# A change to a kernel

A Trainium2 kernel in raw Bass. Each change is traced through the code before it is run; then its result is given, and at the end why.

## The inputs

From the reference program:

~~~python
kernel_name = 'mk_adaln_d1_jaxref_r8_c58ec4'
~~~

The reference program's inputs, by name, type and shape:

~~~text
L0_attn_x: float32 [8, 512, 128]
L0_attn_wq: float32 [1024, 128]
L0_attn_wk: float32 [1024, 128]
L0_attn_wv: float32 [1024, 128]
L0_attn_wo: float32 [128, 1024]
L0_ffn_g_shared: float32 [128]
L0_ffn_W1_s: float32 [2, 128, 512]
L0_ffn_b1_s: float32 [2, 512]
L0_ffn_W2_s: float32 [2, 512, 128]
L0_ffn_b2_s: float32 [2, 128]
L0_ffn_g_routed: float32 [128]
L0_ffn_W1_r: float32 [8, 128, 512]
L0_ffn_b1_r: float32 [8, 512]
L0_ffn_W2_r: float32 [8, 512, 128]
L0_ffn_b2_r: float32 [8, 128]
L0_ffn_centroids: float32 [128, 8]
L0_c: float32 [8, 128]
L0_wmod: float32 [128, 768]
~~~

## The kernel

This version passes the check below. Parts that the changes do not touch are left out, as marked.

~~~python
from contextlib import ExitStack
import concourse.bass as bass
from concourse import mybir
F32 = mybir.dt.float32
F32R = mybir.dt.float32r
ACT = mybir.ActivationFunctionType
ALU = mybir.AluOpType
AX = mybir.AxisListType
ds = bass.ds
P = 128
BATCH, SEQ, C = 8, 512, 128
HEADS, DH = 16, 64
CHUNKS = HEADS
GT = SEQ // HEADS
NPOS = GT * CHUNKS
QUADS = BATCH * SEQ // P
GQ = P // GT
QB = SEQ // P
IT = NPOS // P
KQ = GQ * IT
PAIR = 2
KN = PAIR * KQ
GN = PAIR * GQ
E_S, E_R, HID = 2, 8, 512
E = E_S + E_R
HT = HID // P
EPS_LN = 1e-5
EPS_RMS = float(2.0 ** -23)
NEG = -1.0
TOPK = 2
RING_S, RING_T, RING_P = 2, 2, 4
STEPS = QUADS // PAIR
Q_AT, K_AT, V_AT = (0, 7), (3, 11), 2
Y_AT = 8
RING_G, RING_O = 4, 3
class Count:
    def __init__(self, eng, n):
        self.eng, self.n = eng, n
    def __call__(self, sem, per, count):
        if isinstance(self.n, int):
            if self.n * per + count > 0:
                self.eng.wait_ge(sem, self.n * per + count)
        else:
            self.eng.wait_ge(sem, self.n * per + count)
def chain(eng, sem):
    seen = [0]
    def link(ins):
        seen[0] += 1
        ins.then_inc(sem, 1)
        eng.wait_ge(sem, seen[0])
    return link
def prepare(nc, t, dram):
    with ExitStack() as ctx:
        sem = lambda name: ctx.enter_context(nc.semaphore(name))
        sb = lambda name, shape, dt=F32: ctx.enter_context(nc.sbuf_tensor(name, shape, dt))
        loaded_x, loaded_c, loaded_w = sem("loaded_x"), sem("loaded_c"), sem("loaded_w")
        ident_ready, exp_c, silu_ready, modT_done, modB_done = map(
            sem, ("ident_ready", "exp_c", "silu_ready", "modT_done", "modB_done"))
        modB_copied, var_ready, std_ready, z_ready, zT_done, hT_ready = map(
            sem, ("modB_copied", "var_ready", "std_ready", "z_ready", "zT_done", "hT_ready"))
        dchain, achain, pchain = sem("dve_chain_a"), sem("act_chain_a"), sem("pool_chain_a")
        cT, sc, ec = sb("cT", [P, BATCH]), sb("sc", [P, BATCH]), sb("ec", [P, BATCH])
        scB = sb("scB", [P, BATCH, P])
        wmod = sb("wmod", [P, 6 * C])
        z = sb("z", [P, 2, QB, C])
        gsign = sb("gsign", [P, BATCH, C])
        pmod = ctx.enter_context(nc.psum_tensor("pmod", [P, 2, 512], F32))
        pT = ctx.enter_context(nc.psum_tensor("pT", [P, 2, 512], F32))
        pm = ctx.enter_context(nc.psum_tensor("pm", [P, 2, BATCH], F32))
        block = ctx.enter_context(nc.Block())
        @block.sync
        def _(sp):
            sp.dma_start(cT[:], dram["cT"]).then_inc(loaded_c, 16)
            sp.dma_start(wmod[:], dram["wmod"]).then_inc(loaded_c, 16)
            sp.dma_start(t["x"][:], dram["x"].rearrange("(q p) c -> p q c", p=P)).then_inc(loaded_x, 16)
            for name in ("wq", "wk", "wv", "wo"):
                sp.dma_start(t[name][:], dram[name + "T"]).then_inc(loaded_w, 16)
            sp.wait_ge(loaded_w, 4 * 16)
            sp.wait_ge(loaded_x, 16)
        @block.gpsimd
        def _(pool):
            link = chain(pool, pchain)
            link(pool.memset(t["ident"][:], 0.0))
            pool.affine_select(out=t["ident"][:], in_=t["ident"][:], compare_op=ALU.not_equal, fill=1.0,
                               base=0, pattern=[[-1, P]], channel_multiplier=1).then_inc(ident_ready, 1)
            link(pool.memset(t["hT"][:, QUADS:QUADS + 2, :], 0.0))
        @block.scalar
        def _(act):
            act.wait_ge(loaded_c, 32)
            act.activation(ec[:], cT[:], ACT.Exp, scale=NEG).then_inc(exp_c, 1)
            for b in range(BATCH):
                act.wait_ge(modB_done, b + 1)
                act.activation(t["modB"][:, :, b, :], pmod[:, b % 2, :].rearrange("p (k c) -> p k c", c=C),
                               ACT.Copy).then_inc(modB_copied, 1)
            act.wait_ge(var_ready, 1)
            act.activation(t["rstd"][:], t["var"][:], ACT.Sqrt).then_inc(std_ready, 1)
        @block.tensor
        def _(pe):
            pe.wait_ge(silu_ready, 1)
            for k in range(2):
                mm = pe.matmul(pm[:, k, :], wmod[:, k * C:(k + 1) * C], sc[:], start=True, stop=True)
            mm.then_inc(modT_done, 1)
            pe.wait_ge(silu_ready, 2)
            for b in range(BATCH):
                if b >= 2:
                    pe.wait_ge(modB_copied, b - 1)
                pe.matmul(pmod[:, b % 2, :], scB[:, b, :], wmod[:, 2 * C:6 * C], start=True,
                          stop=True).then_inc(modB_done, 1)
            pe.wait_ge(ident_ready, 1)
            for b in range(BATCH):
                pe.wait_ge(z_ready, b + 1)
                if b >= 2:
                    pe.wait_ge(hT_ready, b - 1)
                for q in range(QB):
                    mm = pe.transpose(pT[:, b % 2, q * P:(q + 1) * P], z[:, b % 2, q, :], t["ident"][:])
                mm.then_inc(zT_done, 1)
        @block.vector
        def _(dve):
            link = chain(dve, dchain)
            dve.wait_ge(exp_c, 1)
            link(dve.tensor_scalar(ec[:], ec[:], 1.0, None, ALU.add))
            link(dve.reciprocal(ec[:], ec[:]))
            dve.tensor_tensor(sc[:], ec[:], cT[:], ALU.mult).then_inc(silu_ready, 1)
            dve.wait_ge(silu_ready, 1)
            dve.tensor_copy(scB[:], sc[:].unsqueeze(2).to_broadcast([P, BATCH, P])).then_inc(silu_ready, 1)
            dve.wait_ge(loaded_x, 16)
            layernorm_stats(dve, link, t)
            dve.tensor_scalar(t["var"][:], t["var"][:], EPS_LN, None, ALU.add).then_inc(var_ready, 1)
            dve.wait_ge(modT_done, 1)
            link(dve.tensor_copy(t["saT"][:], pm[:, 0, :]))
            link(dve.tensor_scalar(t["caT"][:], pm[:, 1, :], 1.0, None, ALU.add))
            dve.wait_ge(std_ready, 1)
            link(dve.reciprocal(t["rstd"][:], t["rstd"][:]))
            for b in range(BATCH + 1):
                if b < BATCH:
                    if b >= 2:
                        dve.wait_ge(zT_done, b - 1)
                    for q in range(QB):
                        k = b * QB + q
                        ins = dve.tensor_scalar(z[:, b % 2, q, :], t["x"][:, k, :], t["mean"][:, k:k + 1],
                                                t["rstd"][:, k:k + 1], ALU.subtract, ALU.mult)
                    ins.then_inc(z_ready, 1)
                if b >= 1:
                    dve.wait_ge(zT_done, b)
                    dve.tensor_scalar(t["hT"][:, (b - 1) * QB:b * QB, :].rearrange("p q c -> p (q c)"),
                                      pT[:, (b - 1) % 2, :], t["caT"][:, b - 1:b], t["saT"][:, b - 1:b],
                                      ALU.mult, ALU.add).then_inc(hT_ready, 1)
            dve.wait_ge(loaded_w, 4 * 16)
            link(dve.tensor_scalar(t["wq"][:], t["wq"][:], float(DH) ** -0.5, None, ALU.mult))
            dve.wait_ge(modB_copied, BATCH)
            for k in (0, 3):
                g = t["modB"][:, k, :, :]
                link(dve.tensor_scalar(gsign[:], g, 0.0, 2.0, ALU.is_ge, ALU.mult))
                link(dve.tensor_scalar(gsign[:], gsign[:], -1.0, None, ALU.add))
                link(dve.tensor_tensor(g, g, gsign[:], ALU.mult))
                link(dve.tensor_scalar(g, g, 0.25, None, ALU.max))
                link(dve.tensor_tensor(g, g, gsign[:], ALU.mult))
            link(dve.tensor_scalar(t["modB"][:, 2, :, :], t["modB"][:, 2, :, :], 1.0, None, ALU.add))
def layernorm_stats(dve, link, t):
    st = t["stats"]
    for q in range(QUADS):
        ins = dve.bn_stats(st[:, q, :], t["x"][:, q, :])
    link(ins)
    me, m2e, mo, m2o = (st[:, :, k] for k in (1, 2, 4, 5))
    link(dve.tensor_tensor(t["mean"][:], me, mo, ALU.add))
    link(dve.tensor_tensor(t["var"][:], me, mo, ALU.subtract))
    link(dve.tensor_scalar(t["mean"][:], t["mean"][:], 0.5, None, ALU.mult))
    link(dve.scalar_tensor_tensor(out=t["var"][:], in0=t["var"][:], scalar=C / 4.0, in1=t["var"][:],
                                  op0=ALU.mult, op1=ALU.mult))
    link(dve.tensor_tensor(t["var"][:], t["var"][:], m2e, ALU.add))
    link(dve.tensor_tensor(t["var"][:], t["var"][:], m2o, ALU.add))
    link(dve.tensor_scalar(t["var"][:], t["var"][:], 1.0 / C, None, ALU.mult))
def attend(nc, t):
    with ExitStack() as ctx:
        sem = lambda name: ctx.enter_context(nc.semaphore(name))
        sb = lambda name, shape, dt=F32: ctx.enter_context(nc.sbuf_tensor(name, shape, dt))
        psum = lambda name, n: ctx.enter_context(nc.psum_tensor(name, [P, n, 512], F32))
        hq_ready, y_done, y_out = sem("hq_ready"), sem("y_done"), sem("y_out")
        q_done, k_done, v_done = sem("q_done"), sem("k_done"), sem("v_done")
        q_hi, k_hi, v_hi, ol_out = sem("q_hi"), sem("k_hi"), sem("v_hi"), sem("ol_out")
        q_lo, k_lo, v_lo = sem("q_lo"), sem("k_lo"), sem("v_lo")
        pv_done, o_out = sem("pv_done"), sem("o_out")
        s_done, max_done, exp_done, rden_done, p_scaled, t_done, t_hi, t_lo = map(
            sem, ("s_done", "max_done", "exp_done", "rden_done", "p_scaled", "t_done", "t_hi", "t_lo"))
        pool_turn = sem("pool_turn")
        hq = sb("hq", [P, 2, P])
        Q = sb("Q", [P, 2, GQ, NPOS], F32R)
        KH = sb("KH", [P, 2, GQ, NPOS], F32R)
        KL = sb("KL", [P, 2, GQ, NPOS], F32R)
        V = sb("V", [P, 2, GQ, IT, 2, DH], F32R)
        prob = sb("prob", [P, RING_P, NPOS])
        PH = sb("PH", [P, 2, IT, NPOS], F32R)
        PL = sb("PL", [P, 2, IT, NPOS], F32R)
        OL = sb("OL", [DH, NPOS])
        O = sb("O", [P, CHUNKS // 2, P])
        nmax, den, rden = (sb(name, [P, RING_P]) for name in ("nmax", "den", "rden"))
        ps_s, ps_t, ps_o, ps_qk, ps_v, ps_y = (
            psum("ps_s", RING_S), psum("ps_t", RING_T), psum("ps_o", 1), psum("ps_qk", 1), psum("ps_v", 1),
            psum("ps_y", 1))
        hT, ident = t["hT"], t["ident"]
        def within(n, per, index):
            return not isinstance(n, int) or 0 <= n * per + index < STEPS * per
        def project(pe, n, k):
            cnt, g, kq = Count(pe, n), k // IT, k % KQ
            nxt, slot = 1 - (g // GQ) % 2, g % GQ
            if kq in Q_AT + K_AT:
                isq = kq in Q_AT
                half = (Q_AT if isq else K_AT).index(kq)
                f = 2 * (k // KQ) + half
                if isq:
                    cnt(k_lo, 4 * PAIR, 2 * (f + 2))
                else:
                    cnt(q_lo, 2 * PAIR, f + 3)
                if isq and half == 0:
                    cnt(hq_ready, PAIR, k // KQ + 2)
                w = t["wq"] if isq else t["wk"]
                for c in range(4):
                    pair = 4 * half + c
                    mm = pe.matmul(ps_qk[:, 0, c * P:(c + 1) * P], w[:, pair * P:(pair + 1) * P], hq[:, nxt, :],
                                   start=True, stop=True)
                mm.then_inc(q_done if isq else k_done, 1)
            if k % IT == V_AT:
                cnt(v_lo, GN, g + GQ)
                wv = t["wv"][:].rearrange("p (a c d) -> p c a d", c=4, d=DH)
                for c in range(4):
                    mm = pe.matmul(ps_v[c * GT:(c + 1) * GT, 0, 0:IT * DH],
                                   hq[:, nxt, slot * GT:(slot + 1) * GT], wv[:, c], start=True, stop=True,
                                   tile_position=(0, c * GT))
                mm.then_inc(v_done, 1)
        def pe_tile(pe, n, k):
            cnt, g, i = Count(pe, n), k // IT, k % IT
            if within(n, KN, k):
                par, slot = (g // GQ) % 2, g % GQ
                if k % KQ == 0:
                    cnt(q_lo, 2 * PAIR, 2 * (k // KQ) + 2)
                    cnt(k_lo, 4 * PAIR, 4 * (k // KQ) + 4)
                cnt(exp_done, KN, k - RING_S + 1)
                for part in (KH, KL):
                    mm = pe.matmul(ps_s[:, k % RING_S, :], Q[:, par, slot, i * P:(i + 1) * P],
                                   part[:, par, slot, :], start=(part is KH), stop=(part is KL))
                mm.then_inc(s_done, 1)
                project(pe, n, k)
            kt = k - 2
            if within(n, KN, kt):
                cnt(p_scaled, KN, kt + 1)
                cnt(t_lo, KN, kt - RING_T + 1)
                for a in range(IT):
                    mm = pe.transpose(ps_t[:, kt % RING_T, a * P:(a + 1) * P],
                                      prob[:, kt % RING_P, a * P:(a + 1) * P], ident[:])
                mm.then_inc(t_done, 1)
            if i in (3, 0):
                gt, a0 = (g - 1, 0) if i == 3 else (g - 2, 2)
                if within(n, GN, gt):
                    if a0 == 0:
                        cnt(t_lo, KN, IT * (gt + 1))
                        cnt(v_lo, GN, gt + 1)
                        cnt(o_out, GN, gt)
                    par, slot = (gt // GQ) % 2, gt % GQ
                    for a in (a0, a0 + 1):
                        for part in (PH, PL):
                            mm = pe.matmul(ps_o[:, 0, :], V[:, par, slot, a].rearrange("p h d -> p (h d)"),
                                           part[:, gt % 2, a, :], start=(a == 0 and part is PH),
                                           stop=(a == IT - 1 and part is PL))
                    if a0:
                        mm.then_inc(pv_done, 1)
            qt = k // KQ - 1
            if k % KQ == Y_AT and within(n, PAIR, qt):
                cnt(o_out, GN, GQ * (qt + 1))
                cnt(y_out, PAIR, qt)
                for c in range(CHUNKS // 2):
                    mm = pe.matmul(ps_y[:, 0, 0:C], O[:, c, :], t["wo"][:, c * C:(c + 1) * C], start=(c == 0),
                                   stop=(c == CHUNKS // 2 - 1))
                mm.then_inc(y_done, 1)
        def by_group(rows):
            return ps_qk[rows, 0, :].rearrange("p (c g t) -> p c g t", c=4, g=GQ)
        def into_groups(buf, rows, par, half, odd):
            v = buf[rows, par, :, :].rearrange("p g (c o t) -> p o c g t", o=2, t=GT)
            return v[:, odd, 4 * half:4 * half + 4]
        HALF = (slice(0, DH), slice(DH, P))
        def act_project(act, n, k):
            cnt, g, kq = Count(act, n), k // IT, k % KQ
            nxt, slot = 1 - (g // GQ) % 2, g % GQ
            if kq in Q_AT:
                half = Q_AT.index(kq)
                cnt(q_done, 2 * PAIR, 2 * (k // KQ) + half + 3)
                for odd in range(2):
                    ins = act.activation(into_groups(Q, HALF[0], nxt, half, odd), by_group(HALF[odd]), ACT.Copy)
                ins.then_inc(q_hi, 1)
            for odd in range(2):
                if kq - odd in K_AT:
                    half = K_AT.index(kq - odd)
                    cnt(k_done, 2 * PAIR, 2 * (k // KQ) + half + 3)
                    for rows in HALF:
                        ins = act.activation(into_groups(KH, rows, nxt, half, odd), by_group(HALF[odd]), ACT.Copy)
                    ins.then_inc(k_hi, 1)
            if k % IT == V_AT:
                cnt(v_done, GN, g + GQ + 1)
                cnt(pv_done, GN, g - GQ + 1)
                act.activation(V[:, nxt, slot, :, 0, :], ps_v[:, 0, 0:IT * DH].rearrange("p (a d) -> p a d", d=DH),
                               ACT.Copy).then_inc(v_hi, 1)
        def act_tile(act, n, k):
            cnt, g, i = Count(act, n), k // IT, k % IT
            if within(n, KN, k):
                cnt(max_done, KN, k + 1)
                cnt(t_done, KN, k - RING_P + 1)
                r = k % RING_P
                act.activation(prob[:, r, :], ps_s[:, k % RING_S, :], ACT.Exp, bias=nmax[:, r:r + 1],
                               accum_out=den[:, r:r + 1]).then_inc(exp_done, 1)
                act_project(act, n, k)
            kt = k - 2
            if within(n, KN, kt):
                gt, it = kt // IT, kt % IT
                cnt(t_done, KN, kt + 1)
                if it == 0:
                    cnt(pv_done, GN, gt - 1)
                act.activation(PH[:, gt % 2, :, it * P:(it + 1) * P],
                               ps_t[:, kt % RING_T, :].rearrange("p (a q) -> p a q", a=IT),
                               ACT.Copy).then_inc(t_hi, 1)
            gt = g - 2
            if i == 1 and within(n, GN, gt):
                cnt(pv_done, GN, gt + 1)
                act.activation(OL[:], ps_o[HALF[1], 0, :], ACT.Copy).then_inc(ol_out, 1)
        def dve_project(dve, n, k):
            cnt, g, kq = Count(dve, n), k // IT, k % KQ
            nxt, slot = 1 - (g // GQ) % 2, g % GQ
            if kq in Q_AT:
                half = Q_AT.index(kq)
                cnt(q_hi, 2 * PAIR, 2 * (k // KQ) + half + 3)
                for odd in range(2):
                    ins = dve.tensor_tensor(into_groups(Q, HALF[1], nxt, half, odd), by_group(HALF[odd]),
                                            into_groups(Q, HALF[0], nxt, half, odd), ALU.subtract)
                ins.then_inc(q_lo, 1)
            for odd in range(2):
                if kq - odd in K_AT:
                    half = K_AT.index(kq - odd)
                    cnt(k_hi, 4 * PAIR, 2 * (2 * (k // KQ) + half + 2) + odd + 1)
                    for rows in HALF:
                        ins = dve.tensor_tensor(into_groups(KL, rows, nxt, half, odd), by_group(HALF[odd]),
                                                into_groups(KH, rows, nxt, half, odd), ALU.subtract)
                    ins.then_inc(k_lo, 1)
            if k % IT == V_AT:
                cnt(v_hi, GN, g + GQ + 1)
                dve.tensor_tensor(V[:, nxt, slot, :, 1, :], ps_v[:, 0, 0:IT * DH].rearrange("p (a d) -> p a d", d=DH),
                                  V[:, nxt, slot, :, 0, :], ALU.subtract).then_inc(v_lo, 1)
        def dve_tile(dve, n, k):
            cnt, g, i = Count(dve, n), k // IT, k % IT
            if within(n, KN, k):
                cnt(s_done, KN, k + 1)
                dve.tensor_reduce(nmax[:, k % RING_P:k % RING_P + 1], ps_s[:, k % RING_S, :], AX.X, ALU.max,
                                  negate=True).then_inc(max_done, 1)
            gt = g - 2
            if i == 2 and within(n, GN, gt):
                slot = gt % GQ
                cnt(ol_out, GN, gt + 1)
                if slot == 0:
                    cnt(y_done, PAIR, gt // GQ)
                for odd in range(2):
                    v = "p (c o t) -> p o c t"
                    ins = dve.tensor_tensor(O[HALF[odd], :, slot * GT:(slot + 1) * GT],
                                            ps_o[HALF[0], 0, :].rearrange(v, o=2, t=GT)[:, odd],
                                            OL[:].rearrange(v, o=2, t=GT)[:, odd], ALU.add)
                ins.then_inc(o_out, 1)
            kt = k - 3
            if within(n, KN, kt):
                gt, it = kt // IT, kt % IT
                cnt(t_hi, KN, kt + 1)
                dve.tensor_tensor(PL[:, gt % 2, :, it * P:(it + 1) * P],
                                  ps_t[:, kt % RING_T, :].rearrange("p (a q) -> p a q", a=IT),
                                  PH[:, gt % 2, :, it * P:(it + 1) * P], ALU.subtract).then_inc(t_lo, 1)
            if within(n, KN, k):
                r = k % RING_P
                cnt(exp_done, KN, k + 1)
                dve.reciprocal(rden[:, r:r + 1], den[:, r:r + 1]).then_inc(rden_done, 1)
            if within(n, KN, k - 1):
                dve_project(dve, n, k - 1)
            qt = k // KQ - 1
            if k % KQ == Y_AT + 1 and within(n, PAIR, qt):
                cnt(y_done, PAIR, qt + 1)
                dve.tensor_copy(hT[:, ds(n * PAIR + qt, 1), :].rearrange("p q c -> p (q c)"),
                                ps_y[:, 0, 0:C]).then_inc(y_out, 1)
        def pool_tile(pool, n, k):
            cnt, r = Count(pool, n), k % RING_P
            cnt(rden_done, KN, k + 1)
            pool.sem_inc(pool_turn, 1)
            pool.tensor_scalar(prob[:, r, :], prob[:, r, :], rden[:, r:r + 1], 1.0, ALU.mult,
                               ALU.mult).then_inc(p_scaled, 1)
            if k % KQ == 1:
                quad = k // KQ
                cnt(v_done, GN, GQ * (quad + 1))
                pool.tensor_copy(hq[:, quad, :], hT[:, ds(n * PAIR + quad + 2, 1), :].rearrange("p q c -> p (q c)")
                                 ).then_inc(hq_ready, 1)
        def steps(eng, tile):
            for k in range(KN):
                tile(eng, 0, k)
            with eng.Fori(1, STEPS) as n:
                for k in range(KN):
                    tile(eng, n, k)
        block = ctx.enter_context(nc.Block())
        @block.tensor
        def _(pe):
            for k in range(KQ, KN):
                project(pe, -1, k)
            steps(pe, pe_tile)
            for k in range(Y_AT + 2):
                pe_tile(pe, STEPS, k)
        @block.scalar
        def _(act):
            for k in range(KQ, KN):
                act_project(act, -1, k)
            steps(act, act_tile)
            for k in range(Y_AT + 2):
                act_tile(act, STEPS, k)
        @block.vector
        def _(dve):
            for k in range(KQ, KN):
                dve_project(dve, -1, k)
            steps(dve, dve_tile)
            for k in range(Y_AT + 2):
                dve_tile(dve, STEPS, k)
        @block.gpsimd
        def _(pool):
            for quad in range(2):
                pool.tensor_copy(hq[:, quad, :], hT[:, quad, :]).then_inc(hq_ready, 1)
            steps(pool, pool_tile)
def route(nc, t, dram):
    with ExitStack() as ctx:
        sem = lambda name: ctx.enter_context(nc.semaphore(name))
        sb = lambda name, shape, dt=F32: ctx.enter_context(nc.sbuf_tensor(name, shape, dt))
        (w1_loaded, w_loaded, lower_ready, var_ready, std_ready, u_ready, ms_ready, mse_ready, rms_ready, un_ready,
         tr_done, uT_ready, unT_ready, logit_done, logit_ready, expl) = map(
            sem, ("w1_loaded", "w_loaded", "lower_ready", "var_ready2", "std_ready2", "u_ready", "ms_ready", "mse_ready",
                  "rms_ready", "un_ready", "tr_done", "uT_ready", "unT_ready", "logit_done", "logit_ready", "expl"))
        dchain, pchain = sem("dve_chain_c"), sem("pool_chain_c")
        z = sb("z2", [P, 2, QB, C])
        sq = sb("sq", [P, 2, C])
        un = sb("un", [P, 2, QB, C])
        ms, rr = sb("ms", [P, QUADS]), sb("rr", [P, QUADS])
        uT = sb("uT", [P, 2, 512])
        logit = sb("logit", [P, QUADS, E_R])
        lower = sb("lower", [P, E_R, E_R])
        gt_, eq = sb("gt_", [P, QUADS, E_R, E_R]), sb("eq", [P, QUADS, E_R, E_R])
        rank, ssum = sb("rank", [P, QUADS, E_R]), sb("ssum", [P, QUADS])
        p_u = ctx.enter_context(nc.psum_tensor("p_u", [P, 2, 512], F32))
        p_n = ctx.enter_context(nc.psum_tensor("p_n", [P, 2, 512], F32))
        p_l = ctx.enter_context(nc.psum_tensor("p_l", [P, 2, 512], F32))
        block = ctx.enter_context(nc.Block())
        x, y = t["x"], t["hT"]
        @block.sync
        def _(sp):
            for name in ("cent", "g2"):
                sp.dma_start(t[name][:], dram[name]).then_inc(w_loaded, 16)
            for e in range(E_S):
                sp.dma_start(t["w1"][:, e, :], dram["w1s"][e]).then_inc(w1_loaded, 16)
                sp.dma_start(t["w2"][:, e, :, :], dram["w2s"][e].rearrange("(h p) c -> p h c", p=P)).then_inc(w_loaded, 16)
            for e in range(E_R):
                sp.dma_start(t["w1"][:, E_S + e, :], dram["w1r"][e]).then_inc(w1_loaded, 16)
                sp.dma_start(t["w2"][:, E_S + e, :, :], dram["w2r"][e].rearrange("(h p) c -> p h c", p=P)).then_inc(w_loaded, 16)
            sp.dma_start(t["b1"][:, 0:E_S * HT], dram["b1s"]).then_inc(w_loaded, 16)
            sp.dma_start(t["b1"][:, E_S * HT:], dram["b1r"]).then_inc(w_loaded, 16)
            sp.dma_start(t["b2"][0:E_S, :], dram["b2s"]).then_inc(w_loaded, 16)
            sp.dma_start(t["b2"][E_S:E, :], dram["b2r"]).then_inc(w_loaded, 16)
            sp.wait_ge(w_loaded, 16 * (6 + E))
        @block.gpsimd
        def _(pool):
            link = chain(pool, pchain)
            link(pool.memset(lower[:], 1.0))
            pool.affine_select(out=lower[:], in_=lower[:], compare_op=ALU.is_gt, fill=0.0, base=0,
                               pattern=[[1, E_R], [-1, E_R]], channel_multiplier=0).then_inc(lower_ready, 1)
        @block.scalar
        def _(act):
            act.wait_ge(var_ready, 1)
            act.activation(t["rstd"][:], t["var"][:], ACT.Sqrt).then_inc(std_ready, 1)
            for k in range(QUADS):
                if k % QB == 0:
                    act.wait_ge(u_ready, k // QB + 1)
                if k >= 2:
                    act.wait_ge(ms_ready, k - 1)
                act.activation(sq[:, k % 2, :], t["u"][:, k, :], ACT.Square, accum_out=ms[:, k:k + 1]).then_inc(ms_ready, 1)
            act.wait_ge(mse_ready, 1)
            act.activation(rr[:], rr[:], ACT.Sqrt).then_inc(rms_ready, 1)
            for b in range(BATCH + 1):
                if b < BATCH:
                    act.wait_ge(tr_done, b + 1)
                    if b >= 2:
                        act.wait_ge(logit_done, b - 1)
                    act.activation(uT[:, b % 2, :], p_u[:, b % 2, :], ACT.Copy).then_inc(uT_ready, 1)
                if b >= 1:
                    act.wait_ge(logit_done, b)
                    act.activation(logit[:, (b - 1) * QB:b * QB, :],
                                   p_l[:, (b - 1) % 2, 0:QB * E_R].rearrange("p (q e) -> p q e", e=E_R),
                                   ACT.Copy).then_inc(logit_ready, 1)
            act.wait_ge(logit_ready, BATCH)
            act.activation(logit[:], logit[:], ACT.Exp, scale=NEG).then_inc(expl, 1)
        @block.tensor
        def _(pe):
            pe.wait_ge(w_loaded, 16 * (6 + E))
            for b in range(BATCH + 1):
                if b < BATCH:
                    pe.wait_ge(un_ready, b + 1)
                    if b >= 2:
                        pe.wait_ge(uT_ready, b - 1)
                        pe.wait_ge(unT_ready, b - 1)
                    for q in range(QB):
                        pe.transpose(p_u[:, b % 2, q * P:(q + 1) * P], t["u"][:, b * QB + q, :], t["ident"][:])
                        mm = pe.transpose(p_n[:, b % 2, q * P:(q + 1) * P], un[:, b % 2, q, :], t["ident"][:])
                    mm.then_inc(tr_done, 1)
                if b >= 1:
                    pe.wait_ge(uT_ready, b)
                    if b >= 3:
                        pe.wait_ge(logit_ready, b - 2)
                    for q in range(QB):
                        mm = pe.matmul(p_l[:, (b - 1) % 2, q * E_R:(q + 1) * E_R], uT[:, (b - 1) % 2, q * P:(q + 1) * P],
                                       t["cent"][:], start=True, stop=True)
                    mm.then_inc(logit_done, 1)
        @block.vector
        def _(dve):
            link = chain(dve, dchain)
            def spread(k, b):
                return t["modB"][:, k, b, :].unsqueeze(1).to_broadcast([P, QB, C])
            for b in range(BATCH):
                yb = y[:, b * QB:(b + 1) * QB, :]
                ins = dve.tensor_tensor(yb, yb, spread(0, b), ALU.mult)
            link(ins)
            for b in range(BATCH):
                sl = slice(b * QB, (b + 1) * QB)
                ins = dve.tensor_tensor(x[:, sl, :], x[:, sl, :], y[:, sl, :], ALU.add)
            link(ins)
            layernorm_stats(dve, link, t)
            dve.tensor_scalar(t["var"][:], t["var"][:], EPS_LN, None, ALU.add).then_inc(var_ready, 1)
            dve.wait_ge(std_ready, 1)
            link(dve.reciprocal(t["rstd"][:], t["rstd"][:]))
            for b in range(BATCH):
                sl = slice(b * QB, (b + 1) * QB)
                for k in range(b * QB, (b + 1) * QB):
                    ins = dve.tensor_scalar(z[:, b % 2, k % QB, :], x[:, k, :], t["mean"][:, k:k + 1],
                                            t["rstd"][:, k:k + 1], ALU.subtract, ALU.mult)
                link(ins)
                link(dve.tensor_tensor(t["u"][:, sl, :], z[:, b % 2, :, :], spread(2, b), ALU.mult))
                dve.tensor_tensor(t["u"][:, sl, :], t["u"][:, sl, :], spread(1, b), ALU.add).then_inc(u_ready, 1)
# ... lines 540 to 543 left out
            for b in range(BATCH + 1):
                if b < BATCH:
                    if b >= 2:
                        dve.wait_ge(tr_done, b - 1)
                    for k in range(b * QB, (b + 1) * QB):
                        ins = dve.tensor_scalar(un[:, b % 2, k % QB, :], t["u"][:, k, :], rr[:, k:k + 1], None, ALU.mult)
                    ins.then_inc(un_ready, 1)
                if b >= 1:
                    dve.wait_ge(tr_done, b)
# ... lines 553 to 578 left out
def mix(nc, t, dram):
    with ExitStack() as ctx:
        sem = lambda name: ctx.enter_context(nc.semaphore(name))
        sb = lambda name, shape, dt=F32: ctx.enter_context(nc.sbuf_tensor(name, shape, dt))
# ... lines 583 to 585 left out
        G = sb("G", [P, RING_G, 512])
# ... lines 587 to 590 left out
        p_h = ctx.enter_context(nc.psum_tensor("p_h", [P, RING_G, 512], F32))
        p_o = ctx.enter_context(nc.psum_tensor("p_o", [P, RING_O, 512], F32))
        p_g = ctx.enter_context(nc.psum_tensor("p_g", [P, 512], F32))
        block = ctx.enter_context(nc.Block())
        units = [(e, h) for e in range(E) for h in range(HT)]
        U = len(units)
        SUMS = 1 + E_R
        sum_of = lambda e: max(0, e - E_S + 1)
        closes = lambda u: units[u][1] == HT - 1 and units[u][0] >= E_S - 1
        @block.gpsimd
        def _(pool):
            with pool.Fori(0, BATCH) as b:
                pool.wait_ge(gT_done, b + 1)
                pool.tensor_copy(gq[:], t["gate"][:, ds(b * QB, QB), :]).then_inc(gq_ready, 1)
        @block.tensor
        def _(pe):
            pe.sem_inc(w2_done, RING_G)
            pe.sem_inc(gT_done, 1)
            with pe.Fori(0, BATCH) as b:
                pe.wait_ge(gq_ready, b + 1)
                for q in range(QB):
                    mm = pe.transpose(p_g[0:E, q * P:(q + 1) * P], gq[:, q, :], t["ident"][:])
                mm.then_inc(gT_done, 1)
                def second(u):
                    e, h = units[u]
                    s = sum_of(e)
                    first = h == 0 and e in (0, *range(E_S, E))
                    if first:
                        pe.wait_ge(out_taken, b * SUMS + s + 1)
                    if u == 0:
                        pe.wait_ge(gT_ready, b + 1)
                        for q in range(QB):
                            pe.matmul(p_o[:, s % RING_O, q * P:(q + 1) * P], gT[:, q, :], t["b2"][:], start=(q == 0),
                                      stop=False, skip_group_check=True)
                    pe.wait_ge(g_ready, b * U + u + 1)
                    for q in range(QB):
                        mm = pe.matmul(p_o[:, s % RING_O, q * P:(q + 1) * P], G[:, u % RING_G, q * P:(q + 1) * P],
                                       t["w2"][:, e, h, :], start=(first and q == 0 and u > 0), stop=closes(u),
                                       skip_group_check=True)
                    mm.then_inc(w2_done, 1)
                for u in range(U + 1):
                    if u < U:
                        e, h = units[u]
                        pe.matmul(p_h[:, u % RING_G, :], t["w1"][:, e, h * P:(h + 1) * P],
                                  t["unT"][:, ds(b * 512, 512)], start=True, stop=True).then_inc(h_done, 1)
                    if u >= 1:
                        second(u - 1)
        @block.scalar
        def _(act):
            with act.Fori(0, BATCH) as b:
                for u in range(U):
                    act.wait_ge(w2_done, b * U + u + 1)
                    act.wait_ge(h_done, b * U + u + 1)
                    act.activation(G[:, u % RING_G, :], p_h[:, u % RING_G, :], ACT.Gelu,
                                   bias=t["b1"][:, u:u + 1]).then_inc(g_ready, 1)
        @block.vector
        def _(dve):
            dve.sem_inc(out_taken, RING_O)
            with dve.Fori(0, BATCH) as b:
                dve.wait_ge(gT_done, b + 2)
                dve.tensor_copy(gT[:].rearrange("e q p -> e (q p)"), p_g[0:E, :]).then_inc(gT_ready, 1)
                for s in range(SUMS):
                    last = (E_S + s) * HT
                    if s:
                        dve.wait_ge(acc_ready, b * SUMS + s)
                    dve.wait_ge(w2_done, b * U + last + RING_G)
                    bank = p_o[:, s % RING_O, :].rearrange("p (q c) -> p q c", c=C)
                    if s == 0:
                        ins = dve.tensor_tensor(acc[:], bank, t["u"][:, ds(b * QB, QB), :], ALU.add)
                    else:
                        for q in range(QB):
                            gate = t["gate"][:].rearrange("p q e -> p (q e)")[:, ds(b * (QB * E) + q * E + E_S + s - 1, 1)]
                            ins = dve.scalar_tensor_tensor(out=acc[:, q, :], in0=bank[:, q, :], scalar=gate,
                                                           in1=acc[:, q, :], op0=ALU.mult, op1=ALU.add)
                    ins.then_inc(acc_ready, 1)
                    dve.wait_ge(acc_ready, b * SUMS + s + 1)
                    dve.sem_inc(out_taken, 1)
                dve.wait_ge(stored, b * 16 + 16)
                dve.tensor_tensor(res[:], acc[:], t["modB"][:, 3, ds(b, 1), :].to_broadcast([P, QB, C]),
                                  ALU.mult).then_inc(res_ready, 1)
                dve.wait_ge(res_ready, b * 2 + 1)
                dve.tensor_tensor(res[:], res[:], t["x"][:, ds(b * QB, QB), :], ALU.add).then_inc(res_ready, 1)
        @block.sync
        def _(sp):
            sp.sem_inc(stored, 16)
            out = dram["out"].rearrange("(b q p) c -> b p q c", q=QB, p=P)
            with sp.Fori(0, BATCH) as b:
                sp.wait_ge(res_ready, b * 2 + 2)
                sp.dma_start(out[ds(b, 1)].rearrange("b p q c -> (b p) q c"), res[:]).then_inc(stored, 16)
            sp.wait_ge(stored, 16 * (BATCH + 1))
def program(nc, dram):
    with ExitStack() as ctx:
        t = {}
        def keep(name, shape, dt=F32):
            t[name] = ctx.enter_context(nc.sbuf_tensor("t_" + name, shape, dt))
        keep("ident", [P, P])
        keep("x", [P, QUADS, C])
        keep("hT", [P, QUADS + 2, P])
        keep("modB", [P, 4, BATCH, C])
        for name in ("mean", "var", "rstd"):
# ... lines 691 to 694 left out
        with ExitStack() as first:
            for name in ("wq", "wk", "wv", "wo"):
                t[name] = first.enter_context(nc.sbuf_tensor("t_" + name, [P, CHUNKS * DH], F32))
# ... lines 698 to 710 left out
def kernel(L0_attn_x, L0_attn_wq, L0_attn_wk, L0_attn_wv, L0_attn_wo, L0_ffn_g_shared, L0_ffn_W1_s, L0_ffn_b1_s,
# ... lines 712 to 729 left out
    dram = {k[:-5]: nc.dram_tensor(k, v.shape, F32, kind="ExternalInput").ap() for k, v in arrays.items()}
    dram["out"] = nc.dram_tensor("out_dram", (BATCH * SEQ, C), F32, kind="ExternalOutput").ap()
    program(nc, dram)
    r = run_bass_kernel_spmd(nc, [arrays], core_ids=[0])
    return r.results[0]["out_dram"].reshape(BATCH, SEQ, C)
~~~

## The check

Each version is built for the chip and then run in the instruction-level simulator with its race detector on. The run must end, and the outputs must be finite and agree with the reference within bounds. A version can fail by a data race, a semaphore race, a deadlock, NaN or inf, wrong values, a read of memory that it has not written, or a refusal by the build. The simulator fills memory that was never written with NaN and refuses most reads of bytes that still belong to an earlier tile.

## Change 1, to the kernel above

~~~diff
--- before.py
+++ after.py
@@ -30,8 +30,9 @@
 TOPK = 2
 RING_S, RING_T, RING_P = 2, 2, 4
 STEPS = QUADS // PAIR
-Q_AT, K_AT, V_AT = (0, 7), (3, 11), 2
-Y_AT = 8
+T_LAG = 3
+Q_AT, K_AT, V_AT = (4, 11), (0, 8), 0
+Y_AT = 10
 RING_G, RING_O = 4, 3
 class Count:
     def __init__(self, eng, n):
@@ -194,36 +195,38 @@
         OL = sb("OL", [DH, NPOS])
         O = sb("O", [P, CHUNKS // 2, P])
         nmax, den, rden = (sb(name, [P, RING_P]) for name in ("nmax", "den", "rden"))
-        ps_s, ps_t, ps_o, ps_qk, ps_v, ps_y = (
-            psum("ps_s", RING_S), psum("ps_t", RING_T), psum("ps_o", 1), psum("ps_qk", 1), psum("ps_v", 1),
-            psum("ps_y", 1))
+        ps_s, ps_t, ps_o, ps_q, ps_k, ps_vy = (
+            psum("ps_s", RING_S), psum("ps_t", RING_T), psum("ps_o", 1), psum("ps_q", 1), psum("ps_k", 1),
+            psum("ps_vy", 1))
+        ps_v, ps_y = ps_vy[:, 0, 0:IT * DH], ps_vy[:, 0, IT * DH:IT * DH + C]
         hT, ident = t["hT"], t["ident"]
         def within(n, per, index):
             return not isinstance(n, int) or 0 <= n * per + index < STEPS * per
         def project(pe, n, k):
             cnt, g, kq = Count(pe, n), k // IT, k % KQ
             nxt, slot = 1 - (g // GQ) % 2, g % GQ
-            if kq in Q_AT + K_AT:
-                isq = kq in Q_AT
-                half = (Q_AT if isq else K_AT).index(kq)
+            for at, w, bank, low, parts, done in ((Q_AT, t["wq"], ps_q, q_lo, 2, q_done),
+                                                  (K_AT, t["wk"], ps_k, k_lo, 4, k_done)):
+                if kq not in at:
+                    continue
+                half = at.index(kq)
                 f = 2 * (k // KQ) + half
-                if isq:
-                    cnt(k_lo, 4 * PAIR, 2 * (f + 2))
-                else:
-                    cnt(q_lo, 2 * PAIR, f + 3)
-                if isq and half == 0:
+                cnt(low, parts * 2 * PAIR, parts * (f + 2))
+                if half == 0:
                     cnt(hq_ready, PAIR, k // KQ + 2)
-                w = t["wq"] if isq else t["wk"]
                 for c in range(4):
                     pair = 4 * half + c
-                    mm = pe.matmul(ps_qk[:, 0, c * P:(c + 1) * P], w[:, pair * P:(pair + 1) * P], hq[:, nxt, :],
+                    mm = pe.matmul(bank[:, 0, c * P:(c + 1) * P], w[:, pair * P:(pair + 1) * P], hq[:, nxt, :],
                                    start=True, stop=True)
-                mm.then_inc(q_done if isq else k_done, 1)
+                mm.then_inc(done, 1)
             if k % IT == V_AT:
                 cnt(v_lo, GN, g + GQ)
+                if kq > Y_AT:
+                    cnt(y_out, PAIR, k // KQ)
+                cnt(hq_ready, PAIR, k // KQ + 2)
                 wv = t["wv"][:].rearrange("p (a c d) -> p c a d", c=4, d=DH)
                 for c in range(4):
-                    mm = pe.matmul(ps_v[c * GT:(c + 1) * GT, 0, 0:IT * DH],
+                    mm = pe.matmul(ps_v[c * GT:(c + 1) * GT, :],
                                    hq[:, nxt, slot * GT:(slot + 1) * GT], wv[:, c], start=True, stop=True,
                                    tile_position=(0, c * GT))
                 mm.then_inc(v_done, 1)
@@ -232,15 +235,15 @@
             if within(n, KN, k):
                 par, slot = (g // GQ) % 2, g % GQ
                 if k % KQ == 0:
-                    cnt(q_lo, 2 * PAIR, 2 * (k // KQ) + 2)
-                    cnt(k_lo, 4 * PAIR, 4 * (k // KQ) + 4)
+                    cnt(q_lo, 4 * PAIR, 4 * (k // KQ) + 4)
+                    cnt(k_lo, 8 * PAIR, 8 * (k // KQ) + 8)
                 cnt(exp_done, KN, k - RING_S + 1)
                 for part in (KH, KL):
                     mm = pe.matmul(ps_s[:, k % RING_S, :], Q[:, par, slot, i * P:(i + 1) * P],
                                    part[:, par, slot, :], start=(part is KH), stop=(part is KL))
                 mm.then_inc(s_done, 1)
                 project(pe, n, k)
-            kt = k - 2
+            kt = k - T_LAG
             if within(n, KN, kt):
                 cnt(p_scaled, KN, kt + 1)
                 cnt(t_lo, KN, kt - RING_T + 1)
@@ -248,8 +251,8 @@
                     mm = pe.transpose(ps_t[:, kt % RING_T, a * P:(a + 1) * P],
                                       prob[:, kt % RING_P, a * P:(a + 1) * P], ident[:])
                 mm.then_inc(t_done, 1)
-            if i in (3, 0):
-                gt, a0 = (g - 1, 0) if i == 3 else (g - 2, 2)
+            if i in (0, 1):
+                gt, a0 = g - 2, 2 * i
                 if within(n, GN, gt):
                     if a0 == 0:
                         cnt(t_lo, KN, IT * (gt + 1))
@@ -266,13 +269,14 @@
             qt = k // KQ - 1
             if k % KQ == Y_AT and within(n, PAIR, qt):
                 cnt(o_out, GN, GQ * (qt + 1))
-                cnt(y_out, PAIR, qt)
+                live = within(n, KN, k)
+                cnt(v_lo, GN, g + GQ + 1 if live else GQ)
                 for c in range(CHUNKS // 2):
-                    mm = pe.matmul(ps_y[:, 0, 0:C], O[:, c, :], t["wo"][:, c * C:(c + 1) * C], start=(c == 0),
+                    mm = pe.matmul(ps_y, O[:, c, :], t["wo"][:, c * C:(c + 1) * C], start=(c == 0),
                                    stop=(c == CHUNKS // 2 - 1))
                 mm.then_inc(y_done, 1)
-        def by_group(rows):
-            return ps_qk[rows, 0, :].rearrange("p (c g t) -> p c g t", c=4, g=GQ)
+        def by_group(bank, rows):
+            return bank[rows, 0, :].rearrange("p (c g t) -> p c g t", c=4, g=GQ)
         def into_groups(buf, rows, par, half, odd):
             v = buf[rows, par, :, :].rearrange("p g (c o t) -> p o c g t", o=2, t=GT)
             return v[:, odd, 4 * half:4 * half + 4]
@@ -284,19 +288,19 @@
                 half = Q_AT.index(kq)
                 cnt(q_done, 2 * PAIR, 2 * (k // KQ) + half + 3)
                 for odd in range(2):
-                    ins = act.activation(into_groups(Q, HALF[0], nxt, half, odd), by_group(HALF[odd]), ACT.Copy)
-                ins.then_inc(q_hi, 1)
+                    act.activation(into_groups(Q, HALF[0], nxt, half, odd), by_group(ps_q, HALF[odd]),
+                                   ACT.Copy).then_inc(q_hi, 1)
             for odd in range(2):
                 if kq - odd in K_AT:
                     half = K_AT.index(kq - odd)
                     cnt(k_done, 2 * PAIR, 2 * (k // KQ) + half + 3)
                     for rows in HALF:
-                        ins = act.activation(into_groups(KH, rows, nxt, half, odd), by_group(HALF[odd]), ACT.Copy)
+                        ins = act.activation(into_groups(KH, rows, nxt, half, odd), by_group(ps_k, HALF[odd]), ACT.Copy)
                     ins.then_inc(k_hi, 1)
             if k % IT == V_AT:
                 cnt(v_done, GN, g + GQ + 1)
                 cnt(pv_done, GN, g - GQ + 1)
-                act.activation(V[:, nxt, slot, :, 0, :], ps_v[:, 0, 0:IT * DH].rearrange("p (a d) -> p a d", d=DH),
+                act.activation(V[:, nxt, slot, :, 0, :], ps_v.rearrange("p (a d) -> p a d", d=DH),
                                ACT.Copy).then_inc(v_hi, 1)
         def act_tile(act, n, k):
             cnt, g, i = Count(act, n), k // IT, k % IT
@@ -307,7 +311,7 @@
                 act.activation(prob[:, r, :], ps_s[:, k % RING_S, :], ACT.Exp, bias=nmax[:, r:r + 1],
                                accum_out=den[:, r:r + 1]).then_inc(exp_done, 1)
                 act_project(act, n, k)
-            kt = k - 2
+            kt = k - T_LAG
             if within(n, KN, kt):
                 gt, it = kt // IT, kt % IT
                 cnt(t_done, KN, kt + 1)
@@ -317,30 +321,32 @@
                                ps_t[:, kt % RING_T, :].rearrange("p (a q) -> p a q", a=IT),
                                ACT.Copy).then_inc(t_hi, 1)
             gt = g - 2
-            if i == 1 and within(n, GN, gt):
+            if i == 2 and within(n, GN, gt):
                 cnt(pv_done, GN, gt + 1)
                 act.activation(OL[:], ps_o[HALF[1], 0, :], ACT.Copy).then_inc(ol_out, 1)
+            qt = k // KQ - 1
+            if k % KQ == Y_AT + 1 and within(n, PAIR, qt):
+                cnt(y_done, PAIR, qt + 1)
+                act.activation(hT[:, ds(n * PAIR + qt, 1), :].rearrange("p q c -> p (q c)"), ps_y,
+                               ACT.Copy).then_inc(y_out, 1)
         def dve_project(dve, n, k):
             cnt, g, kq = Count(dve, n), k // IT, k % KQ
             nxt, slot = 1 - (g // GQ) % 2, g % GQ
-            if kq in Q_AT:
-                half = Q_AT.index(kq)
-                cnt(q_hi, 2 * PAIR, 2 * (k // KQ) + half + 3)
-                for odd in range(2):
-                    ins = dve.tensor_tensor(into_groups(Q, HALF[1], nxt, half, odd), by_group(HALF[odd]),
-                                            into_groups(Q, HALF[0], nxt, half, odd), ALU.subtract)
-                ins.then_inc(q_lo, 1)
-            for odd in range(2):
-                if kq - odd in K_AT:
-                    half = K_AT.index(kq - odd)
-                    cnt(k_hi, 4 * PAIR, 2 * (2 * (k // KQ) + half + 2) + odd + 1)
-                    for rows in HALF:
-                        ins = dve.tensor_tensor(into_groups(KL, rows, nxt, half, odd), by_group(HALF[odd]),
-                                                into_groups(KH, rows, nxt, half, odd), ALU.subtract)
-                    ins.then_inc(k_lo, 1)
-            if k % IT == V_AT:
+            for part in range(1, 5):
+                f = 2 * (k // KQ)
+                if part <= 2 and kq - part in Q_AT:
+                    half, odd = Q_AT.index(kq - part), part - 1
+                    cnt(q_hi, 4 * PAIR, 2 * (f + half + 2) + odd + 1)
+                    dve.tensor_tensor(into_groups(Q, HALF[1], nxt, half, odd), by_group(ps_q, HALF[odd]),
+                                      into_groups(Q, HALF[0], nxt, half, odd), ALU.subtract).then_inc(q_lo, 1)
+                if kq - part in K_AT:
+                    half, odd, rows = K_AT.index(kq - part), (part - 1) // 2, HALF[(part - 1) % 2]
+                    cnt(k_hi, 4 * PAIR, 2 * (f + half + 2) + odd + 1)
+                    dve.tensor_tensor(into_groups(KL, rows, nxt, half, odd), by_group(ps_k, HALF[odd]),
+                                      into_groups(KH, rows, nxt, half, odd), ALU.subtract).then_inc(k_lo, 1)
+            if k % IT == V_AT + 1:
                 cnt(v_hi, GN, g + GQ + 1)
-                dve.tensor_tensor(V[:, nxt, slot, :, 1, :], ps_v[:, 0, 0:IT * DH].rearrange("p (a d) -> p a d", d=DH),
+                dve.tensor_tensor(V[:, nxt, slot, :, 1, :], ps_v.rearrange("p (a d) -> p a d", d=DH),
                                   V[:, nxt, slot, :, 0, :], ALU.subtract).then_inc(v_lo, 1)
         def dve_tile(dve, n, k):
             cnt, g, i = Count(dve, n), k // IT, k % IT
@@ -349,7 +355,7 @@
                 dve.tensor_reduce(nmax[:, k % RING_P:k % RING_P + 1], ps_s[:, k % RING_S, :], AX.X, ALU.max,
                                   negate=True).then_inc(max_done, 1)
             gt = g - 2
-            if i == 2 and within(n, GN, gt):
+            if i == 3 and within(n, GN, gt):
                 slot = gt % GQ
                 cnt(ol_out, GN, gt + 1)
                 if slot == 0:
@@ -360,7 +366,7 @@
                                             ps_o[HALF[0], 0, :].rearrange(v, o=2, t=GT)[:, odd],
                                             OL[:].rearrange(v, o=2, t=GT)[:, odd], ALU.add)
                 ins.then_inc(o_out, 1)
-            kt = k - 3
+            kt = k - T_LAG - 1
             if within(n, KN, kt):
                 gt, it = kt // IT, kt % IT
                 cnt(t_hi, KN, kt + 1)
@@ -371,13 +377,7 @@
                 r = k % RING_P
                 cnt(exp_done, KN, k + 1)
                 dve.reciprocal(rden[:, r:r + 1], den[:, r:r + 1]).then_inc(rden_done, 1)
-            if within(n, KN, k - 1):
-                dve_project(dve, n, k - 1)
-            qt = k // KQ - 1
-            if k % KQ == Y_AT + 1 and within(n, PAIR, qt):
-                cnt(y_done, PAIR, qt + 1)
-                dve.tensor_copy(hT[:, ds(n * PAIR + qt, 1), :].rearrange("p q c -> p (q c)"),
-                                ps_y[:, 0, 0:C]).then_inc(y_out, 1)
+                dve_project(dve, n, k)
         def pool_tile(pool, n, k):
             cnt, r = Count(pool, n), k % RING_P
             cnt(rden_done, KN, k + 1)
@@ -401,21 +401,21 @@
             for k in range(KQ, KN):
                 project(pe, -1, k)
             steps(pe, pe_tile)
-            for k in range(Y_AT + 2):
+            for k in range(Y_AT + 3):
                 pe_tile(pe, STEPS, k)
         @block.scalar
         def _(act):
             for k in range(KQ, KN):
                 act_project(act, -1, k)
             steps(act, act_tile)
-            for k in range(Y_AT + 2):
+            for k in range(Y_AT + 3):
                 act_tile(act, STEPS, k)
         @block.vector
         def _(dve):
             for k in range(KQ, KN):
                 dve_project(dve, -1, k)
             steps(dve, dve_tile)
-            for k in range(Y_AT + 2):
+            for k in range(Y_AT + 3):
                 dve_tile(dve, STEPS, k)
         @block.gpsimd
         def _(pool):
~~~

### Trace

1. The diff in order.
 - Constants: T_LAG=3; Q_AT=(4,11), K_AT=(0,8), V_AT=0, Y_AT=10.
 - PSUM: ps_qk splits into ps_q and ps_k; ps_v and ps_y become columns 0:256 and 256:384 of one bank, ps_vy.
 - project: the waits on q_lo, k_lo and hq_ready are rewritten; V gains y_out and hq_ready waits.
 - pe_tile: new q_lo/k_lo counts, transposes three tiles behind, PV at i=0,1. The y matmuls lose the y_out wait and gain a v_lo wait.
 - ACT: q_hi increments twice per fill, OL at i=2, and ACT takes the y copy into hT.
 - DVE: Q in 2 parts, K in 4, V one tile later, O at i=3, PL at lag 4, dve_project(k) instead of k-1.
 - Tails run 13 tiles.

2. Constants in force: GT=32, GQ=4, IT=4, KQ=16, KN=32, GN=8, PAIR=2, STEPS=16. PSUM banks: 2+2+1+1+1+1 = 8 of 8, so the allocation fits. `ps_v` and `ps_y` are now access patterns, and every use (`ps_v[c * GT:(c + 1) * GT, :]`, `ps_v.rearrange(...)`, `ps_y`) treats them as 2-D ones.

3. K semaphores. DVE increments k_lo at kq=1..4 and 9..12: 4 per fill, 16 per n. PE waits `parts * 2 * PAIR`=16 per n plus 4(f+2). Prologue (n=-1, f=2,3): 0, then 4. At n=0, f=0: 8, equal to the two prologue fills. Scores at k=0 want 8, at k=16 want 16. k_hi rises 2 per fill; DVE part 1 at n=-1 waits -8+2·4+1=1, part 3 waits 2, and ACT issues those at kq=0 and kq=1. Every count matches its producer.

4. Q semaphores. q_lo: 2 per fill, 8 per n. The prologue waits are 0 and 2; n=0 f=0 wants 4; scores at k=0 want 4. q_hi is now 2 per fill, and DVE waits 1,2,3,4 through the prologue. The last Q part lands at kq=13, before the scores at the next kq=0. Could DVE read Q before ACT finishes? DVE part 1 reads bank partitions 0-63 after the first q_hi, while ACT may still read partitions 64-127. The Trainium skill's PSUM page states that different quadrants of one bank may be accessed at once. In SBUF the odd=1 columns ACT writes are disjoint from the odd=0 columns DVE reads. No overlap results.

5. The hq buffers. Pool overwrites hq[quad] at kq=1 after v_done reaches n·8+4(quad+1). At n=0,k=1 that is 4, the prologue V at kq=12. The last Q read of the same buffer is at kq=11, earlier on PE, and the TensorE page has matmuls completing in program order. At n=0,k=17 the count is 8, the V of k=12, again past Q at 11. New data: K and V at n=0,k=16 wait for 3, which pool gives at k=1; n=1,k=0 waits for 4, given at k=17. Prologue waits for 1.

6. The shared bank ps_vy, the suspicious part. Can y be written while V is still being read? At n=0,k=26, g=6: v_lo must reach 6+5=11. Increments by then: 4 prologue plus V at g=0..6, 7 more, so 11. At n=1,k=10 the wait is 8+2+5=15 = 12+3. v_lo follows v_hi, so ACT's read is finished too. Tail: live is False, wait 16·8+4=132, which is 4+128 in total. Y is therefore behind all V readers.

7. Can V overwrite the bank while ACT reads y? Only V at kq=12 follows y at 10. `if kq > Y_AT: cnt(y_out, PAIR, k // KQ)` gives 1 at n=0,k=28, matching y index 0; at n=1,k=12 it gives 2, matching index 1; at n=0,k=12 it gives 0, and no y ran. The prologue gives -1, no wait. The removed y_out wait in front of y is carried by this one: each y is preceded on PE by the previous quad's kq=12 V. For the tail y (index 31), n=15,k=28 waited 31.

8. Accumulation bits in that bank. V's start=True clears bits for the whole bank and quadrant. The eight y matmuls are one uninterrupted Python loop on PE, so no V start falls inside the group; V is single-shot, so y's own clear costs it nothing. The sums stay intact.

9. Softmax rings. Exp k waits t_done k-3, transposes of tile k-4, issued by PE in tile k-1: reachable. rden[r] reuse: DVE at k first waits t_hi ≥ k-3, which follows t_done and p_scaled of tile k-4, hence pool's read. ps_t reuse: transpose k-3 needs t_lo of tile k-5, issued by DVE at k-1. prob and den slots follow the same t_done chain.

10. PV. At k=4g, gt=g-2: t_lo ≥ 4(g-1), last tile 4g-5, which DVE handles at k=4g-1. o_out ≥ gt comes from DVE i=3 of group g-1. v_lo ≥ gt+1 is old. ACT copies OL at i=2 after pv_done, DVE adds at i=3 after ol_out, and PE's next start waits o_out. PH reuse: ACT at 4gt+3 waits pv_done gt-1, PE's tile 4gt+1. V reuse at g waits pv_done g-3, met at group g-2. None of these waits is behind its own producer.

11. y and O. PE at n=1,k=10 waits o_out ≥ 8; group 7's add is DVE's k=7. O slot 0 is rewritten at kq=11 after y_done ≥ 2, which this y supplies. PE k=12 waits y_out from ACT k=11; ACT k=11 needs s_done 12, q_done of kq=11 and t_done of tile 8, all issued in PE tile 11 or earlier. No cycle. ACT writes hT[n·2+qt]; pool read that slot earlier through hq_ready, K/Q/V, y_done. ScalarE may read PSUM and write SBUF.

12. Negative indices and tails. For n=1,k=0, gt=-2 gives par 1, slot 2, PH half 0, the previous quad's third group. Tail tiles 0..2 finish transposes 29..31 with ACT, DVE at 0..3; PV at 0,1,4,5; OL at 2,6; O at 3,7; y at 10; copy at 11. range(13) covers all. The DVE prologue, k=16..31, contains K parts (17-20, 25-28), Q parts (21,22,28,29) and V (17,21,25,29), so it ends with 8, 4 and 4 increments.

13. Prologue progress: PE V at k=20 waits v_lo 1, from DVE k=17 after ACT k=16; K at k=24 waits k_lo 4, from DVE k=20. Both have producers running. Parts left out of kernel, mix, route and program are untouched.

14. Weighing: no count disagreed and no wait lacked a producer. The riskiest new access is y sharing V's bank, closed by `cnt(v_lo, GN, g + GQ + 1 if live else GQ)` on one side and `cnt(y_out, PAIR, k // KQ)` on the other. The version is expected to pass; residual risk lies in the partial overlap of ACT and DVE on ps_q, which is split by quadrant.

Verdict before the run: it passes the check (chance of passing: 90 in 100).

### Result

The version passed the check.

## Why change 1 passed

A near version deadlocked:

~~~text
DeadlockException: Deadlock detected!
simulate(): machine quiescent with 50 timeline(s) still parked — deadlock:
  core 0 I-1676: parked on SemWait { wait: SyncWait { sync_type: semaphore, id: 133, ant_name: Some("max_done"), wait_mode: sem_ge_imm, wait_value: Some(26), wait_reg: None }, receive_overhead_ns: 4 }
  core 0 I-2363: parked on SemWait { wait: SyncWait { sync_type: semaphore, id: 132, ant_name: Some("s_done"), wait_mode: sem_ge_imm, wait_value: Some(26), wait_reg: None }, receive_overhead_ns: 7 }
[cut]
~~~

From that version to this one:

~~~diff
--- before.py
+++ after.py
@@ -33,5 +33,5 @@
 T_LAG = 3
 Q_AT, K_AT, V_AT = (4, 11), (0, 8), 0
-Y_AT = 8
+Y_AT = 10
 RING_G, RING_O = 4, 3
 class Count:
@@ -270,5 +270,6 @@
             if k % KQ == Y_AT and within(n, PAIR, qt):
                 cnt(o_out, GN, GQ * (qt + 1))
-                cnt(v_lo, GN, g + GQ + (V_AT == 0))
+                live = within(n, KN, k)
+                cnt(v_lo, GN, g + GQ + 1 if live else GQ)
                 for c in range(CHUNKS // 2):
                     mm = pe.matmul(ps_y, O[:, c, :], t["wo"][:, c * C:(c + 1) * C], start=(c == 0),
@@ -325,5 +326,5 @@
                 act.activation(OL[:], ps_o[HALF[1], 0, :], ACT.Copy).then_inc(ol_out, 1)
             qt = k // KQ - 1
-            if k % KQ == Y_AT + 2 and within(n, PAIR, qt):
+            if k % KQ == Y_AT + 1 and within(n, PAIR, qt):
                 cnt(y_done, PAIR, qt + 1)
                 act.activation(hT[:, ds(n * PAIR + qt, 1), :].rearrange("p q c -> p (q c)"), ps_y,
~~~

The change lets y share PSUM bank `ps_vy` with V, so PE must wait for V's readers before the y matmuls. The fragile point is when that wait can be met. At n=0, k=26, g=6, `cnt(v_lo, GN, g + GQ + 1 if live else GQ)` asks for 11. There are 4 increments from the prologue and 7 from g=0..6. The last comes from DVE tile 25 (`if k % IT == V_AT + 1:`), which first needs `s_done` 26 from PE tile 25. With `Y_AT = 10`, PE has issued that before it waits.

With `Y_AT = 8` the same 11 is demanded in PE tile 24. DVE tile 25 cannot begin without `s_done` 26, which PE would only issue afterwards. The message shows exactly that wait, with ACT behind it on `max_done` 26. PE's own park is cut from the message, but the code fixes it.

Two further lines matter, though the near run stopped before them (not run). In the tail the old count is 128+2+4+1=135 against 132 increments in all; `live` makes it 132. Keeping the copy at `Y_AT + 2` would put it in ACT tile 12, behind the `v_done` wait of the V that itself waits for `y_out`. The copy at `Y_AT + 1` avoids this.

The rule, from the code: each queue waits in order, so an increment must not lie behind the wait it satisfies.

The trace in hindsight. The forecast was right. Step 6 decided it, with steps 7 and 11: the counts 11, 15 and 132 and the `y_out` values 1, 2 and 31 all recount correctly. Step 6 is incomplete, however: it compares totals and does not say that DVE issues the eleventh `v_lo` in tile 25, before PE's y in tile 26. That order is what separates this version from the deadlocked one. Step 11 did test the cycle for the copy in ACT tile 11. The pass settles for the simulator the doubt about ACT and DVE on `ps_q`; for a chip, the support is the PSUM page's rule that different quadrants of one bank may be accessed at once. No step rested on left-out lines.

To carry over. When two PSUM results are merged into one bank and a wait is added between them, check the tile in which the other engine issues the last needed increment and what that tile itself waits for, besides the total count. Recount the wait for the tail, where the producer no longer runs.
